# Choice of PSUM bank for the filler matmuls in the tail of the attention phase of a fused attention and mixture-of-experts kernel

A Trainium2 kernel in raw Bass, reviewed for correctness before it was run.

## The reference

~~~python
import numpy as np
import jax
import jax.numpy as jnp
def _softmax(x, axis=-1):
    return jax.nn.softmax(x, axis=axis)
def _gelu(x):
    return jax.nn.gelu(x, approximate=True)
def _silu(x):
    return jax.nn.silu(x)
def _sigmoid(x):
    return jax.nn.sigmoid(x)
def _layernorm(x, axis=-1, eps=1e-05):
    m = jnp.mean(x, axis=axis, keepdims=True)
    v = jnp.var(x, axis=axis, keepdims=True)
    return (x - m) / jnp.sqrt(v + eps)
def _scatter_add(tgt, idx, src, axis=0):
    return tgt.at[idx].add(src)
def _segment_sum(src, seg, n):
    return jax.ops.segment_sum(src, seg, n)
kernel_name = 'mk_seq_preln_d1_jaxref_r8_a2981b'
def setup_inputs(seed: int=0):
    np.random.seed(seed)
    _w = jnp.asarray
    def _L0_attn_setup():
        import jax, jax.numpy as jnp
        import numpy as np
        D_K, D_MODEL, NUM_HEADS = (64, 128, 16)
        def _xavier(key, shape):
            fan_in, fan_out = (shape[-2], shape[-1])
            limit = float(np.sqrt(6.0 / (fan_in + fan_out)))
            return jax.random.uniform(key, shape, jnp.float32, -limit, limit)
        key = jax.random.key(seed)
        kx, kq, kk, kv, ko = jax.random.split(key, 5)
        x = jax.random.normal(kx, (2, 256, D_MODEL), dtype=jnp.float32)
        w_q = _xavier(kq, (NUM_HEADS, D_MODEL, D_K))
        w_k = _xavier(kk, (NUM_HEADS, D_MODEL, D_K))
        w_v = _xavier(kv, (NUM_HEADS, D_MODEL, D_K))
        w_o = _xavier(ko, (NUM_HEADS * D_K, D_MODEL))
        return {'x': x, 'w_q': w_q, 'w_k': w_k, 'w_v': w_v, 'w_o': w_o}
    _L0_attn_in = _L0_attn_setup()
    def _L0_ffn_setup():
        import math
        import jax, jax.numpy as jnp
        import numpy as np
        B, S, D, F, E = (8, 256, 128, 512, 8)
        CAPACITY_FACTOR = 1.0
        key = jax.random.key(seed)
        k1, k2, k3, k4 = jax.random.split(key, 4)
        x = jax.random.normal(k1, (B, S, D), dtype=jnp.float32)
        Wr = jax.random.normal(k2, (D, E), dtype=jnp.float32) * (1.0 / math.sqrt(D))
        W1 = jax.random.normal(k3, (E, D, F), dtype=jnp.float32) * (1.0 / math.sqrt(D))
        W2 = jax.random.normal(k4, (E, F, D), dtype=jnp.float32) * (1.0 / math.sqrt(F))
        return {'x': x, 'Wr': Wr, 'W1': W1, 'W2': W2}
    _L0_ffn_in = _L0_ffn_setup()
    _d = {'L0_attn_x': _L0_attn_in['x'], 'L0_attn_w_q': _L0_attn_in['w_q'], 'L0_attn_w_k': _L0_attn_in['w_k'], 'L0_attn_w_v': _L0_attn_in['w_v'], 'L0_attn_w_o': _L0_attn_in['w_o'], 'L0_ffn_Wr': _L0_ffn_in['Wr'], 'L0_ffn_W1': _L0_ffn_in['W1'], 'L0_ffn_W2': _L0_ffn_in['W2']}
    _x0 = _d['L0_attn_x']
    _d['L0_attn_x'] = jax.random.normal(jax.random.fold_in(jax.random.key(seed), 1), (4, 1024, 128), dtype=_x0.dtype)
    del _x0
    return _d
def reference(L0_attn_x, L0_attn_w_q, L0_attn_w_k, L0_attn_w_v, L0_attn_w_o, L0_ffn_Wr, L0_ffn_W1, L0_ffn_W2):
    def _L0_attn_ref(x, w_q, w_k, w_v, w_o):
        import jax, jax.numpy as jnp
        import numpy as np
        D_K, D_MODEL, NUM_HEADS = (64, 128, 16)
        def _xavier(key, shape):
            fan_in, fan_out = (shape[-2], shape[-1])
            limit = float(np.sqrt(6.0 / (fan_in + fan_out)))
            return jax.random.uniform(key, shape, jnp.float32, -limit, limit)
        scale = 1.0 / jnp.sqrt(jnp.asarray(D_K, dtype=jnp.float32))
        q = jnp.einsum('bsd,hdk->bhsk', x, w_q)
        k = jnp.einsum('bsd,hdk->bhsk', x, w_k)
        v = jnp.einsum('bsd,hdk->bhsk', x, w_v)
        scores = jnp.einsum('bhqk,bhmk->bhqm', q, k) * scale
        weights = jax.nn.softmax(scores, axis=-1)
        z = jnp.einsum('bhqm,bhmk->bhqk', weights, v)
        b, h, s, dk = z.shape
        z = jnp.transpose(z, (0, 2, 1, 3)).reshape(b, s, h * dk)
        z = jnp.einsum('bse,ed->bsd', z, w_o)
        return x + z
    def _L0_ffn_ref(x, Wr, W1, W2):
        import math
        import jax, jax.numpy as jnp
        import numpy as np
        B, S, D, F, E = (8, 256, 128, 512, 8)
        CAPACITY_FACTOR = 1.0
        b, s, d = x.shape
        t = b * s
        cap = max(math.ceil(t * CAPACITY_FACTOR / E), 1)
        xf = x.reshape(t, d)
        probs = jax.nn.softmax(xf.astype(jnp.float32) @ Wr, axis=-1)
        eidx = jnp.argmax(probs, axis=-1)
        p_tok = jnp.take_along_axis(probs, eidx[:, None], axis=1)[:, 0]
        onehot = jax.nn.one_hot(eidx, E, dtype=jnp.int32)
        rank_all = jnp.cumsum(onehot, axis=0) - onehot
        rank = jnp.take_along_axis(rank_all, eidx[:, None], axis=1)[:, 0]
        keep = rank < cap
        slot = jnp.where(keep, rank, cap)
        dispatch = jnp.zeros((E, cap + 1), dtype=jnp.int32).at[eidx, slot].set(jnp.arange(t, dtype=jnp.int32))
        valid = jnp.zeros((E, cap + 1), dtype=bool).at[eidx, slot].set(keep)
        dispatch = dispatch[:, :cap]
        valid = valid[:, :cap]
        xe = xf[dispatch]
        h = jnp.maximum(jnp.einsum('ecd,edf->ecf', xe, W1), 0.0)
        ye = jnp.einsum('ecf,efd->ecd', h, W2)
        pe = p_tok[dispatch]
        ye = ye * (pe * valid.astype(ye.dtype))[:, :, None]
        y = jnp.zeros((t, d), dtype=x.dtype).at[dispatch.reshape(-1)].add(ye.reshape(E * cap, d).astype(x.dtype))
        return y.reshape(b, s, d)
    x = L0_attn_x
    x = x + _L0_attn_ref(_layernorm(x, axis=-1), L0_attn_w_q, L0_attn_w_k, L0_attn_w_v, L0_attn_w_o)
    x = x + _L0_ffn_ref(_layernorm(x, axis=-1), L0_ffn_Wr, L0_ffn_W1, L0_ffn_W2)
    return x
_drawn_inputs = setup_inputs
def setup_inputs(seed=0):
    import zlib
    import numpy as np
    out = dict(_drawn_inputs(seed))
    spreads = {}
    factors = {}
    for name, (base, spread) in spreads.items():
        noise = np.random.default_rng([zlib.crc32(name.encode()), seed]).standard_normal(out[name].shape)
        drawn = base * np.exp(spread * noise) if base else spread * noise
        out[name] = jnp.asarray(drawn.astype(out[name].dtype))
    for name, factor in factors.items():
        out[name] = (out[name] * factor).astype(out[name].dtype)
    return out
~~~

## The kernel before

This version failed with a data race:

~~~text
PsumBankConflict: PSUM bank conflict (core 0): DVE READ(ps_w) and the earlier PE WRITE(ps_w) both use PSUM bank 3, partitions 0-31, and nothing orders them: the earlier instruction is PE instruction #5333 and engine DVE is only synchronized with PE instructions through #5322. Two engines may not access one 2048-byte PSUM bank within the same 32-partition quadrant at the same time, reads included and whether or not their bytes overlap (here partitions 0-127 on PE and 0-127 on DVE): the bank is one single-ported RAM per partition and the hardware does not arbitrate. On trn2 the NEFF runs to completion and NRT reports TRAINIUM_NC_ERROR_TYPE_PSUM_COLLISION (NRT_EXEC_COMPLETED_WITH_ERR, code 1004), a colliding read can return corrupted data and a colliding Activation or DVE write is mostly dropped; measured for every pairing of a PE write, an Activation read or write and a DVE read or write in one block, clean across quadrants and across banks. Order the two with a semaphore wait, or put them on different banks. (neuron-cc's scheduler fences such pairs, in a pass concourse does not run; Tile serializes the accesses to each PSUM bank.)
Prior Instruction I-18883 :  PE Matmult out=[dt.float32@ps_w_set+1536:[[2048, 128], [1, 128]]] in=[dt.float32@ident_set:[[128, 128], [1, 128]], dt.float32@ident_set:[[128, 128], [1, 128]]] start_tensor_calc=True stop_tensor_calc=True tile_size=(128, 128) tile_position=(0, 0) 
[cut]
~~~

Parts that the change does not touch are left out, as marked.

~~~python
from contextlib import ExitStack
import concourse.bass as bass
from concourse import mybir
F32 = mybir.dt.float32
F32R = mybir.dt.float32r
I32 = mybir.dt.int32
U32 = mybir.dt.uint32
BF16 = mybir.dt.bfloat16
ALU = mybir.AluOpType
ACT = mybir.ActivationFunctionType
AX_X = mybir.AxisListType.X
P = 128
HALF = 512
EPS = 1e-5
OCTS = 4
def block_kernel(nc, x_in, w_q, w_k, w_v, w_o, w_r, w_1, w_2, out):
    B, S, D = x_in.shape
    H, _, DK = w_q.shape
    E, _, F = w_1.shape
    T = B * S
    TT = T // P
    QT = S // P
    KT = S // P
    HT = HALF // P
    PAIRS = B * H // 2
    HALVES = 2 * PAIRS
    HP = H // 2
    CAP = -(-T // E)
    FC = F // P
    ST = CAP // P
    SCALE = 1.0 / float(DK) ** 0.5
    KC = DK + 1
    UNITS = 2 * KT
# ... lines 34 to 40 left out
    W = 2 * D + 2
    slots_d = nc.dram_tensor("tokens_by_slot", (E * CAP, W), F32, kind="Internal").ap()
    out_rows = out.rearrange("b s d -> (b s) d")
    with ExitStack() as ctx:
        def sb(name, shape, dt=F32):
            return ctx.enter_context(nc.sbuf_tensor(name, shape, dt))
        def sem(name):
            return ctx.enter_context(nc.semaphore(name))
        x2 = sb("x2", [P, TT * D])
        ring = sb("ring", [P, KT * S])
        ident = sb("ident", [P, P])
        upper = sb("upper", [P, P], BF16)
        ones_b = sb("ones_b", [P, P], BF16)
# ... lines 54 to 66 left out
        with ExitStack() as later:
            def sb_later(name, shape, dt=F32):
                return later.enter_context(nc.sbuf_tensor(name, shape, dt))
# ... lines 70 to 87 left out
        V = [sb(f"V{i}", [P, KT * P]) for i in range(2)]
# ... lines 89 to 95 left out
        XE = min(E, KT * S // (ST * W))
# ... lines 97 to 104 left out
        ps_w = ctx.enter_context(nc.psum_tensor("ps_w", [P, 2 * S], F32))
        ps_m = [ctx.enter_context(nc.psum_tensor(f"ps_m{i}", [P, S], F32)) for i in range(2)]
        ps_s = [ps_w[:, i * HALF:(i + 1) * HALF] for i in range(3)]
        ps_z = ps_w[:, 3 * HALF:4 * HALF]
        ps_v = [[m[:, :] for m in ps_m], [ps_w[:, 0:S], ps_w[:, S:2 * S]]]
        lent_qk, lent_turn = ps_m[1][:, 0:HALF], ps_m[1][:, HALF:S]
# ... lines 111 to 201 left out
        def turn_bank(b, g):
            return ps_s[g] if b == 0 else lent_turn
        def sums_bank(j, h):
            return lent_qk if (j, h) == (LAST, 0) else ps_s[2]
        end_heads = [[[lent_max, lent_turn]] * 2, [[lent_max, lent_turn], ps_s[0:2]]]
        end_sums = [lent_qk, ps_z]
        end_turns = [lent_qk, lent_max]
        def down_bank(e, st):
            if e == E - 1:
                return [lent_out, lent_max, ps_s[2], lent_turn][st][:, 0:P]
            return [ps_z, lent_out][e % 2][:, st * P:(st + 1) * P]
        def qk_bank(j, use):
            return {(1, 0): ps_s[1], (1, 2): lent_turn}.get((j, use), lent_qk)
        first_k = [ps_m[0][:, g * HALF:(g + 1) * HALF] for g in range(2)]
        first_q = [ps_m[1][:, 0:HALF], ps_z]
        first_keys = ring[:, 0:S]
        first_rest_k, first_rest_q = (a[:, :].bitcast(F32R) for a in acc)
        block = ctx.enter_context(nc.Block())
        LAST_BY_PE = 2
        CLEAR_FROM, CLEARED = 3, 2 * P
        LAST = PAIRS - 1
# ... lines 223 to 235 left out
        SPLIT_IN = {0: 0}
# ... lines 237 to 239 left out
        ROUTE_FROM = PAIRS - 9
# ... lines 241 to 244 left out
        ROUTED = [(b, 0, QT) for b in range(B - 1)] + [(B - 1, g * HT, HT) for g in range(2)]
# ... lines 246 to 391 left out
        def _(pool):
            pool.wait_ge(dve_consts, 2)
            pool.affine_select(out=ident[:, :], in_=ident[:, :], compare_op=ALU.is_equal, fill=0.0,
                               base=0, pattern=[[-1, P]], channel_multiplier=1).then_inc(consts, 1)
            pool.affine_select(out=upper[:, :], in_=upper[:, :], compare_op=ALU.is_gt, fill=0.0,
                               base=0, pattern=[[1, P]], channel_multiplier=-1).then_inc(consts, 1)
            pool.iota(iota_e, pattern=[[0, QT], [1, E]], base=0, channel_multiplier=0,
                      allow_small_or_imprecise_dtypes=True).then_inc(consts, 1)
            pool.wait_ge(consts, 3)
            for n in range(4):
# ... lines 402 to 508 left out
        def _(act):
# ... lines 510 to 595 left out
            def copy_z(j, h):
                act.wait_ge(pv_done, 2 * (2 * j + h) + 2)
                if j >= 2:
                    act.wait_ge(wo_done, out_no(j - 2, h))
                act.activation(z[j % 2][h][:, :], ps_z[:, :], ACT.Copy).then_inc(z_copied, 1)
            def copy_sums_out(j, h):
                act.wait_ge(sums_done, sums_no(j, h))
# ... lines 603 to 610 left out
            def unit(j, oct, k):
# ... lines 612 to 616 left out
                act.wait_ge(scores_ready, 2 * UNITS * j + 8 * oct + k + 1)
                act.activation(P_tile(kt, p), ps_s[k % 3][:, :], ACT.Exp, scale=SCALE).then_inc(exp_done, 1)
            def pair(j, par, b):
                nxt = 1 - par
# ... lines 621 to 674 left out
            cast_first(4, first_q[1], queriesA, second_half)
            copy_max(0, 0, ps_s[0])
            copy_v(0, 0, 0, ps_s[2])
            cast_qk(1, 1, 0)
            copy_v(0, 0, 1, ps_s[0])
            in_order(act, pair)
            act.wait_ge(logits_done, B - 1)
# ... lines 682 to 707 left out
            for e in range(E):
# ... lines 709 to 712 left out
                for c in range(1, FC, 2):
                    act.wait_ge(up_done, e * FC + c + 1)
                    act.activation(rT[e % 2][:, c * HALF:(c + 1) * HALF], ps_s[1][:, :],
                                   ACT.Relu).then_inc(relu_done[1], 1)
        @block.vector
        def _(dve):
            dve.memset(ident[:, :], 1.0).then_inc(dve_consts, 1)
            dve.memset(upper[:, :], 1.0).then_inc(dve_consts, 1)
            dve.memset(ones[:, :], 1.0).then_inc(dve_consts, 1)
# ... lines 722 to 897 left out
                for oct in range(OCTS):
                    v = 8 * j + 6 + 2 * oct
                    h, qt = (1, 2) if oct == 0 else (0, 2 * oct - 2) if oct < 3 else (1, 0)
                    if not (last and oct >= 2):
                        vh, vqt = ((1, 1), (1, 3), (0, 1), (0, 3))[oct]
                        reduce_max(v - 1, vh, vqt, 1)
                        reduce_max(v - 1, vh, vqt, 0)
                    if oct == 2 and last:
                        scale_z(j - 1, 1)
                    if oct == 1 and not first:
                        recip(j - 1, 1, 0)
                    if oct == 3 and known(j, LAST - 1):
                        recip(j, 0, 0)
                    if last and oct == 3:
                        end_half(0)
                    if first and oct == 0:
                        low_qk(1, 1)
                        low_first(6, first_q[1], queriesA, [queriesB[0][0], first_rest_q], slice(HALF, S))
                    if oct < 2 and not last:
                        low_qk(j + 1, 2 + oct)
                    if oct >= 2 and not known(j, LAST - 1, LAST):
                        low_qk(j + 2, oct - 2)
                    if outputs(j, oct) is not None:
                        add_out(*outputs(j, oct), lent_out)
                    if oct == 1 and not first:
                        recip(j - 1, 1, 1)
                    if oct == 3 and known(j, LAST - 1):
                        recip(j, 0, 1)
                    if routed(j, "c") is not None and oct == 2:
                        choose(routed(j, "c"), lent_turn)
                    if routed(j, "d") is not None and oct == 0:
                        find_slots(routed(j, "d"), lent_turn)
                    if not (last and oct >= 1):
                        if oct in (1, 3) and not (first and oct == 1):
                            dve.wait_ge(c_turned, 2 * j + (1 if oct == 1 else 2))
                        reduce_max(v, h, qt, 1)
                        reduce_max(v, h, qt, 0)
                    if oct == 0 and j >= 2:
                        scale_z(j - 2, 1)
                    if oct == (0 if last else 3) and not first:
                        scale_z(j - 1, 0)
                    if oct == 1 and not first:
                        recip(j - 1, 1, 2)
                        recip(j - 1, 1, 3)
                    if oct == 3 and known(j, LAST - 1):
                        recip(j, 0, 2)
                        recip(j, 0, 3)
                    if early(j, 1) is not None and oct in (0, 2):
                        first_moments(early(j, 1), oct // 2)
                    if routed(j, "a") is not None and oct in (0, 2):
                        second_moments(routed(j, "a"), oct // 2)
                    if routed(j, "c") is not None and oct == 2:
                        add_totals(routed(j, "c"))
                    if routed(j, "d") is not None and oct == 0:
                        find_shares(routed(j, "d"))
            first_half, second_half = slice(0, HALF), slice(HALF, S)
            low_first(4, first_q[0], queriesA, [queriesB[0][0], first_rest_q], first_half)
            for v in range(4):
                for p in (1, 0):
                    reduce_max(v, 0, v, p, 1 - v % 2)
            for p in (1, 0):
                reduce_max(4, 1, 0, p)
            low_qk(1, 0)
            in_order(dve, pair)
            end_root(0)
            end_root_done(0)
            choose(B - 1, lent_out)
            end_shift(B - 1)
            add_totals(B - 1)
            find_slots(B - 1, lent_out)
            find_shares(B - 1)
            end_half(1)
            end_root(1)
            choose(B, lent_out)
            end_root_done(1)
            end_shift(B)
            find_slots(B, lent_out)
            find_shares(B)
            ps_t = [lent_qk, lent_turn]
            def finish(e):
                if e < E - 1:
                    dve.wait_ge(down_done, e + 1)
                if e >= 2:
                    dve.wait_ge(stored[e % 2], 16 * ST * (e // 2))
                for n in range(ST):
                    if e == E - 1:
                        dve.wait_ge(last_down, n + 1)
                    dve.scalar_tensor_tensor(out=ye[e % 2][:, n * D:(n + 1) * D], in0=down_bank(e, n),
                                             scalar=xe(e)[:, n, 2 * D:2 * D + 1], in1=xe(e)[:, n, D:2 * D],
                                             op0=ALU.mult, op1=ALU.add).then_inc(ye_ready, 1)
            def low_tokens(e):
                dve.wait_ge(xeT_split, e + 1)
                dve.tensor_tensor(xeT_low[e % 2][:, :], ps_t[e % 2], xeT_high[e % 2][:, :].bitcast(F32),
                                  ALU.subtract).then_inc(xeT_ready, 1)
            for e in range(E):
                piece = slice(e * F, (e + 1) * F)
                dve.wait_ge(w1_split, e + 1)
                dve.tensor_tensor(w1_low[:, piece], w1_sb[:, piece], w1_high[:, piece].bitcast(F32),
                                  ALU.subtract).then_inc(w1_ready, 1)
            low_tokens(0)
            for e in range(E):
                if e >= 2:
                    dve.wait_ge(down_done, e - 1)
                for c in range(0, FC, 2):
                    dve.wait_ge(up_done, e * FC + c + 1)
                    dve.tensor_scalar(rT[e % 2][:, c * HALF:(c + 1) * HALF], ps_s[0][:, :], 0.0, None,
                                      ALU.max).then_inc(relu_done[0], 1)
                    if c == 0 and 2 <= e < E - 1:
                        finish(e - 2)
                    if c == 0 and e == E - 1:
                        finish(E - 2)
                if e + 1 < E:
                    low_tokens(e + 1)
                if e == E - 2:
                    finish(E - 3)
            finish(E - 1)
        @block.tensor
        def _(pe):
            pe.wait_ge(consts, 3)
            pe.wait_ge(dve_consts, 4)
            def spin(times):
                for _ in range(times):
                    pe.matmul(ps_z[:, 0:P], ident[:, :], ident[:, :], start=True, stop=True)
            def turn_h(b, g):
                pe.wait_ge(h_ready, 2 * b + g + 1)
                for i in range(HT):
                    mm = pe.transpose(turn_bank(b, g)[:, i * P:(i + 1) * P], h_tok(b)[:, HT * g + i, :], ident[:, :])
                mm.then_inc(h_turned, 1)
            def project_qk(j, par, use, b):
                half, p = divmod(use, 2)
                w, c = slice(p * P, (p + 1) * P), slice(half * HALF, (half + 1) * HALF)
                bank = qk_bank(j, use)
                if known(j, 1):
                    pe.wait_ge(w_loaded[par], 48)
                    mm = pe.matmul(bank, wst[par][:, w], hT[:, c], start=True, stop=True)
                else:
                    pe.wait_ge(w_low_split, j - 1)
                    pe.wait_ge(low_split, 2 * b + half + 1)
                    pe.matmul(bank, w_low[par][:, w], h_high[:, c], start=True, stop=False)
                    pe.matmul(bank, w_high[par][:, w], h_low[:, c], start=False, stop=False)
                    mm = pe.matmul(bank, w_high[par][:, w], h_high[:, c], start=False, stop=True)
                mm.then_inc(qk_done, 1)
            def project_v(j, par, half, b, bank):
                pe.wait_ge(w_loaded[par], 48 * (j // 2) + 48)
                for i in range(HT):
                    t = b * S + half * HALF + i * P
                    mm = pe.matmul(bank[:, i * P:(i + 1) * P], hT[:, t:t + P],
                                   wst[par][:, 4 * DK:6 * DK], start=True, stop=True)
                mm.then_inc(v_done, 1)
            def project_first(w, c, bank):
                pe.wait_ge(w_loaded[0], 48)
                pe.matmul(bank, wst[0][:, w], hT[:, c], start=True, stop=True).then_inc(qk_done, 1)
            def max_scores(v, par, h, qt, banks=0):
                at = h * HALF + qt * P
                if v >= 4:
                    pe.wait_ge(maxed, 2 * v)
                elif v >= 2:
                    pe.wait_ge(maxed, 2 * (v - 1))
                for kh in range(2):
                    for p in (1, 0):
                        r = slice(p * DK, (p + 1) * DK)
                        mm = pe.matmul(ps_v[banks][p][:, kh * HALF:(kh + 1) * HALF], queriesA[par][p][r, at:at + P],
                                       keysA[par][p][r, kh * HALF:(kh + 1) * HALF], start=True, stop=True)
                        if kh == 1:
                            mm.then_inc(m_done[p], 1)
            def highs_placed(j):
                pe.wait_ge(high_placed[0], 128 * j)
                pe.wait_ge(high_placed[1], 112 * j - 48)
                pe.wait_ge(key_direct, j)
            def later_highs_placed(j):
                pe.wait_ge(high_placed[1], 112 * j)
            def operands_placed(j):
                if j == 0:
                    pe.wait_ge(first_placed[0], 16 * 7)
                    pe.wait_ge(first_low, 2)
                    pe.wait_ge(qk_low, 1)
                    pe.wait_ge(keys_filled, 4)
                else:
                    for s in range(2):
                        pe.wait_ge(low_placed[s], 64 * j)
            def turn_max(j, h, bank):
                pe.wait_ge(maxed, 8 * (2 * j + h) + 8)
                pe.transpose(bank[0:2 * HT, 0:P], mxw[h][:, :], ident[:, :]).then_inc(c_turned, 1)
            def scores(j, par, oct, k):
                h, kt, p = oct // 2, 4 * (oct % 2) + k // 2, k % 2
                if k == 0 and oct == 0:
                    operands_placed(j)
                if k == 0 and oct == 2 and j == 0:
                    pe.wait_ge(first_placed[1], 16 * 3)
                if k == 0 and oct % 2 == 0:
                    pe.wait_ge(c_placed, 32 * (2 * j + h) + 32)
                if not (known(j, 0) and oct == 0 and k < 3):
                    if k == 0:
                        pe.wait_ge(exp_done, 2 * UNITS * j + 8 * oct)
                    if k >= 3:
                        pe.wait_ge(exp_done, 2 * UNITS * j + 8 * oct + k - 2)
                c = slice(h * HALF, (h + 1) * HALF)
                t = slice(kt * P, (kt + 1) * P)
                pe.matmul(ps_s[k % 3][:, :], keysA[par][p][:, t], queriesA[par][p][:, c], start=True, stop=False)
                pe.matmul(ps_s[k % 3][:, :], keysB[par][p][:, t], queriesB[par][p][:, c], start=False,
                          stop=True).then_inc(scores_ready, 1)
            def values(j, par, oct):
                h = oct // 2
                if oct == 0:
                    pe.wait_ge(v_copied, 2 * j + 2)
                if oct == 0 and j == 0:
                    pe.wait_ge(first_low, 4)
                if oct % 2 == 0 and not (known(j, 0) and oct == 0):
                    pe.wait_ge(z_copied, 2 * j + h)
                for i in range(4):
                    kt = 4 * (oct % 2) + i
                    pe.wait_ge(exp_done, 2 * UNITS * j + 8 * oct + 2 * i + 2)
                    for p in range(2):
                        mm = pe.matmul(ps_z[p * DK:(p + 1) * DK, :],
                                       V[par][:, kt * P + p * DK:kt * P + (p + 1) * DK], P_tile(kt, p),
                                       start=(kt == 0), stop=(kt == KT - 1))
                mm.then_inc(pv_done, 1)
            def sums_by_pe(j, h, tiles):
                for kt in tiles:
                    for p in range(2):
                        pe.matmul(sums_bank(j, h)[p * DK:(p + 1) * DK, :], ones[:, :], P_tile(kt, p),
                                  start=(kt == KT - LAST_BY_PE), stop=False)
            def softmax_sums(j, h, by_pe=0):
                bank = sums_bank(j, h)
                pe.wait_ge(summed, 7 * (2 * j + h) + 7 - by_pe)
                if joint(j):
                    for p in range(2):
                        for half in range(2):
                            at = p * DK + half * DK // 2
                            mm = pe.matmul(bank[at:at + DK // 2, :], ones[:, 0:DK // 2],
                                           acc[half][:, p * HALF:(p + 1) * HALF], start=True, stop=True)
                    mm.then_inc(sums_done, 1)
                    return
                for p in range(2):
                    mm = pe.matmul(bank[p * DK:(p + 1) * DK, :], ones[:, :], acc[h][:, p * HALF:(p + 1) * HALF],
                                   start=(by_pe == 0), stop=True)
                mm.then_inc(sums_done, 1)
            def project_out(j, h, bank):
                pe.wait_ge(wo_loaded[j % 3], 16 * (j // 3) + 16)
                pe.wait_ge(z_ready, 2 * j + h + 1)
                if known(j, LAST - 2, LAST - 1) and (j, h) != (LAST - 2, 0):
                    pe.wait_ge(wo_added, out_no(j, h) - 1)
                for i in range(HT):
                    mm = pe.matmul(bank[:, i * P:(i + 1) * P], z[j % 2][h][:, i * P:(i + 1) * P], wo[j % 3][:, :],
                                   start=True, stop=True)
                mm.then_inc(wo_done, 1)
            def turn_h2(b, g):
                pe.wait_ge(h2_ready, 2 * b + g + 1)
                for i in range(HT):
                    mm = pe.transpose(lent_turn[:, i * P:(i + 1) * P], rows[b % 2][:, HT * g + i, 0:D], ident[:, :])
                mm.then_inc(h2_turned, 1)
            def make_logits(u, bank, tiles):
# ... lines 1150 to 1157 left out
                for t in tiles:
                    mm = pe.matmul(bank[:, t * E:(t + 1) * E], h2T[:, (t0 + t) * P:(t0 + t + 1) * P], wr[:, :],
                                   start=True, stop=True)
                if tiles[-1] == nt - 1:
                    mm.then_inc(logits_done, 1)
            def end_turn_sums(h):
# ... lines 1164 to 1166 left out
                for i in range(HT):
                    mm = pe.transpose(end_sums[h][:, i * P:(i + 1) * P], sums[:, i * P:(i + 1) * P], ident[:, :])
                mm.then_inc(sums_turned, 1)
            def end_project(h, tiles):
                pe.wait_ge(wo_loaded[LAST % 3], 16 * (LAST // 3) + 16)
                pe.wait_ge(z_copied, 2 * LAST + h + 1)
                for i in tiles:
                    for p in range(2):
                        r = slice(p * DK, (p + 1) * DK)
                        mm = pe.matmul(end_heads[h][i // 2][p][:, i * P:(i + 1) * P], z[LAST % 2][h][r, i * P:(i + 1) * P], wo[LAST % 3][r, :],
                                       start=True, stop=True)
                    mm.then_inc(end_out, 1)
            def end_turn(h, k):
# ... lines 1180 to 1182 left out
                for i in range(2):
                    mm = pe.transpose(end_turns[k][:, i * P:(i + 1) * P],
                                      rows[(B - 1) % 2][:, h * HT + 2 * k + i, 0:D], ident[:, :])
                mm.then_inc(end_turned, 1)
            def count_ranks(u, bank):
# ... lines 1188 to 1190 left out
                if u > 0:
                    pe.wait_ge(totals_ready, u)
                pe.matmul(bank[:, 0:nt * E], upper[:, :], hot_of(u), start=True, stop=False, skip_group_check=True)
                for t in range(nt - 1):
                    one = hot_of(u)[:, t * E:(t + 1) * E].rearrange("p (o e) -> p o e", o=1)
                    mm = pe.matmul(made[:, t + 1:nt, :], ones_b[:, :], one.to_broadcast([P, nt - 1 - t, E]),
                                   start=False, stop=(u == 0 and t == nt - 2), skip_group_check=True)
                for w in range(u):
                    mm = pe.matmul(made, ones_b[:, :], totals[:, w:w + 1, :].to_broadcast([P, nt, E]),
                                   start=False, stop=(w == u - 1), skip_group_check=True)
                mm.then_inc(ranks_done, 1)
            def pair(j, par, b):
# ... lines 1203 to 1205 left out
                for oct in range(OCTS):
# ... lines 1207 to 1213 left out
                            pe.wait_ge(sums_copied, sums_no(j, 0))
                        scores(j, par, oct, k)
                    if not last and oct < 2:
                        pe.wait_ge(maxed, all_out - 1)
                        project_qk(j + 1, nxt, 1 if first and oct == 0 else 2 + oct, next_b)
                    if oct >= 2 and not known(j, LAST - 1, LAST):
                        pe.wait_ge(maxed, all_out - 1)
                        project_qk(j + 2, par, oct - 2, second_b)
                    if last and oct == 3:
                        end_turn_sums(0)
                        end_project(0, range(HT))
                    if c is not None and oct == 2:
                        pe.wait_ge(maxed, all_out - 1)
                        make_logits(c, lent_turn, range(0, HT))
                    scores(j, par, oct, 3)
                    scores(j, par, oct, 4)
                    if not (last and oct >= 2):
                        pe.wait_ge(maxed, all_out)
                    if not last and oct in (0, 2):
                        project_v(j + 1, nxt, oct // 2, next_b, lent_out)
                    if outputs(j, oct) is not None:
                        project_out(*outputs(j, oct), lent_out)
                    if first and oct == 0:
                        project_qk(1, 1, 2, 0)
                    if turn is not None:
                        turn_h(*turn)
                    if c is not None and oct < 2:
                        turn_h2(c, oct)
                    if c is not None and oct == 2:
                        make_logits(c, lent_turn, range(HT, QT))
                    if routed(j, "d") is not None and oct == 0:
                        count_ranks(routed(j, "d"), lent_turn)
                    if oct == 1:
                        turn_max(j, 1, lent_max)
                    if not last and oct == 3:
                        turn_max(j + 1, 0, lent_max)
                    for k in range(5, 8):
                        scores(j, par, oct, k)
                    v = 8 * j + 6 + 2 * oct
                    visits = not (last and oct >= 1)
                    if visits:
                        if not last and oct < 2:
                            pe.wait_ge(qk_low, 4 * j + 3 + oct)
                        if oct >= 2 and not known(j, LAST - 1, LAST):
                            pe.wait_ge(qk_low, 4 * (j + 1) + oct - 1)
                        if not last and oct in (0, 2):
                            pe.wait_ge(v_copied, 2 * (j + 1) + oct // 2 + 1)
                        if outputs(j, oct) is not None:
                            pe.wait_ge(wo_added, out_no(*outputs(j, oct)))
                        if turn is not None:
                            pe.wait_ge(hT_ready, 2 * turn[0] + turn[1] + 1)
                        if c is not None and oct < 2:
                            pe.wait_ge(h2T_ready, 2 * c + oct + 1)
                        if c is not None and oct == 2:
                            pe.wait_ge(onehot_ready, c + 1)
                        if routed(j, "d") is not None and oct == 0:
                            pe.wait_ge(ranks_read, routed(j, "d") + 1)
                        if oct in (1, 3):
                            pe.wait_ge(c_copied, 2 * j + 2 + oct // 2)
                        if oct == 1:
                            highs_placed(j + 1)
                        if oct == 3:
                            later_highs_placed(j + 1)
                    def visit(v, second):
                        if oct == 0:
                            max_scores(v, par, 1, 2 + second)
                        elif oct < 3:
                            max_scores(v, nxt, 0, 2 * oct - 2 + second)
                        else:
                            max_scores(v, nxt, 1, second)
                    if visits:
                        visit(v, 0)
                    values(j, par, oct)
                    if last and oct == 3:
                        end_turn(0, 0)
                        end_turn(0, 1)
                    if oct == 0 and not first:
                        softmax_sums(j - 1, 1)
                    if oct == 2 and not joint(j):
                        softmax_sums(j, 0)
                    if visits:
                        visit(v + 1, 1)
            spin(16)
            for g in range(2):
                turn_h(0, g)
            first_half, second_half = slice(0, HALF), slice(HALF, S)
            pe.wait_ge(hT_ready, 1)
            project_first(slice(P, 2 * P), first_half, first_k[0])
            pe.wait_ge(hT_ready, 2)
            project_first(slice(P, 2 * P), second_half, first_k[1])
            project_first(slice(0, P), first_half, first_q[0])
            pe.wait_ge(first_cast, 6)
            max_scores(0, 0, 0, 0, 1)
            pe.wait_ge(first_low, 2)
            pe.wait_ge(first_copied, 2)
            max_scores(1, 0, 0, 1)
            for v in range(2, 4):
                max_scores(v, 0, 0, v, 1 - v % 2)
            pe.wait_ge(maxed, 6)
            project_first(slice(0, P), second_half, first_q[1])
            project_v(0, 0, 0, 0, ps_s[2])
            turn_max(0, 0, ps_s[0])
            pe.wait_ge(first_cast, 8)
            max_scores(4, 0, 1, 0)
            project_qk(1, 1, 0, 0)
            pe.wait_ge(c_copied, 1)
            project_v(0, 0, 1, 0, ps_s[0])
            max_scores(5, 0, 1, 1)
            pe.wait_ge(v_copied, 2)
            in_order(pe, pair)
            sums_by_pe(LAST, 1, range(KT - LAST_BY_PE, KT - 1))
            pe.wait_ge(wo_added, 2 * LAST)
            make_logits(B - 1, lent_out, range(HT))
            sums_by_pe(LAST, 1, range(KT - 1, KT))
            count_ranks(B - 1, lent_out)
            softmax_sums(LAST, 1, LAST_BY_PE)
            pe.wait_ge(end_copied, 2)
            end_project(1, range(2))
            end_turn_sums(1)
            end_project(1, range(2, HT))
            spin(12)
            for k in range(2):
                end_turn(1, k)
                make_logits(B, lent_out, range(2 * k, 2 * k + 2))
            count_ranks(B, lent_out)
            spin(32)
            for n in range(HT, QT):
                pe.wait_ge(scattered[B - 1], 16 * n + 16)
                spin(8)
            spin(14)
            ps_t = [lent_qk, lent_turn]
            def turn_tokens(e):
                pe.wait_ge(xe_loaded[e % XE], 16 * (e // XE + 1))
                if e >= 2:
                    pe.wait_ge(xeT_ready, e - 1)
                for i in range(ST):
                    mm = pe.transpose(ps_t[e % 2][:, i * P:(i + 1) * P], xe(e)[:, i, 0:D], ident[:, :])
                mm.then_inc(xe_turned, 1)
            def down(e):
                if e >= 2:
                    pe.wait_ge(ye_ready, ST * (e - 1))
                for i in range(2):
                    pe.wait_ge(relu_done[i], FC // 2 * (e + 1))
                for st in range(ST):
                    for c in range(FC):
                        mm = pe.matmul(down_bank(e, st),
                                       rT[e % 2][:, c * HALF + st * P:c * HALF + (st + 1) * P],
                                       w2_sb[:, (c * E + e) * D:(c * E + e + 1) * D], start=(c == 0), stop=(c == FC - 1))
                    if e == E - 1:
                        mm.then_inc(last_down, 1)
                if e < E - 1:
                    mm.then_inc(down_done, 1)
            pe.wait_ge(w1_ready, E)
            pe.wait_ge(w2_loaded, 16 * FC)
            turn_tokens(0)
            for e in range(E):
                if e + 1 < E:
                    turn_tokens(e + 1)
                pe.wait_ge(xeT_ready, e + 1)
                for c in range(FC):
                    n = e * FC + c
                    if n >= 2:
                        pe.wait_ge(relu_done[n % 2], n // 2)
                    w = slice(e * F + c * P, e * F + (c + 1) * P)
                    pe.matmul(ps_s[n % 2][:, :], w1_low[:, w], xeT_high[e % 2][:, :], start=True, stop=False)
                    pe.matmul(ps_s[n % 2][:, :], w1_high[:, w], xeT_low[e % 2][:, :], start=False, stop=False)
                    pe.matmul(ps_s[n % 2][:, :], w1_high[:, w], xeT_high[e % 2][:, :], start=False,
                              stop=True).then_inc(up_done, 1)
                if 1 <= e < E - 1:
                    down(e - 1)
                if e == E - 2:
                    down(E - 2)
            down(E - 1)
_INS = ["L0_attn_x", "L0_attn_w_q", "L0_attn_w_k", "L0_attn_w_v", "L0_attn_w_o", "L0_ffn_Wr", "L0_ffn_W1", "L0_ffn_W2"]
def kernel(**inputs):
    import numpy as _np
    import concourse.bacc as _bacc
    from concourse import mybir as _mybir
    from concourse.bass_utils import run_bass_kernel_spmd as _run
    nc = _bacc.Bacc("TRN2", target_bir_lowering=False, num_devices=1)
    arrays, args = {}, []
    for name in _INS:
        a = _np.ascontiguousarray(inputs[name])
        arrays[f"in_{name}"] = a
        args.append(nc.dram_tensor(f"in_{name}", a.shape, _mybir.dt.from_np(a.dtype), kind="ExternalInput").ap())
    shape = inputs["L0_attn_x"].shape
    args.append(nc.dram_tensor("out_0", shape, _mybir.dt.float32, kind="ExternalOutput").ap())
    block_kernel(nc, *args)
    r = _run(nc, [arrays], core_ids=[0])
    return r.results[0]["out_0"]
~~~

## The change

The tensor engine issues filler matmuls of the identity so that its clock stays up while it waits for other engines. The change gives `spin` a bank argument. The twelve fillers after the last output projection now go to `ps_s[2]`, so `ps_z` keeps the transposed softmax sums for the vector engine to read. All other fillers stay on `ps_z`.

~~~diff
--- before.py
+++ after.py
@@ -1014,11 +1014,11 @@
         @block.tensor
         def _(pe):
             pe.wait_ge(consts, 3)
             pe.wait_ge(dve_consts, 4)
-            def spin(times):
+            def spin(times, bank=ps_z):
                 for _ in range(times):
-                    pe.matmul(ps_z[:, 0:P], ident[:, :], ident[:, :], start=True, stop=True)
+                    pe.matmul(bank[:, 0:P], ident[:, :], ident[:, :], start=True, stop=True)
             def turn_h(b, g):
                 pe.wait_ge(h_ready, 2 * b + g + 1)
                 for i in range(HT):
                     mm = pe.transpose(turn_bank(b, g)[:, i * P:(i + 1) * P], h_tok(b)[:, HT * g + i, :], ident[:, :])
@@ -1330,9 +1330,9 @@
             pe.wait_ge(end_copied, 2)
             end_project(1, range(2))
             end_turn_sums(1)
             end_project(1, range(2, HT))
-            spin(12)
+            spin(12, ps_s[2])
             for k in range(2):
                 end_turn(1, k)
                 make_logits(B, lent_out, range(2 * k, 2 * k + 2))
             count_ranks(B, lent_out)
~~~

## The check

The check is the build for the chip, then a run in the instruction-level simulator with its race detector on. The run must end, and the outputs must be finite and agree with the reference within bounds. The ways it can end:

A. it passes
B. a data race: two accesses to the same memory (SBUF, PSUM or DRAM) that nothing orders, a PSUM bank conflict among them
C. a semaphore race: a wait that different increments can meet, or an increment or clear that is not ordered with a wait and can change what the wait sees
D. deadlock or hang: instructions wait on each other for ever, whether the build finds the cycle, the simulator stops, or the run times out
E. NaN or inf turns up in an output or on the way
F. wrong values: finite, but they differ from the reference by more than the check allows
G. a read of memory that was never written or still holds another tile's data, or an access out of bounds
H. the build refuses the kernel: no space, an operand or instruction that the hardware rules do not allow, or a check of the builder such as low-precision accumulation
I. the chip stops the program with an error

## The review, before the run

**Old conflict, bank 3.** `end_sums = [lent_qk, ps_z]`, so `end_turn_sums(1)` transposes the last sums into `ps_z`. DVE reads them after `sums_turned`. The old `spin(12)` wrote that bank a few instructions later with no wait. The message fits: DVE is synchronized through #5322, plausibly the last transpose. Four projection matmuls follow, so #5333 lies among the twelve fillers whether or not the two waits are counted. With those fillers gone from `ps_z`, nothing here writes bank 3 after the transposes until `spin(32)`.

**Bank 2, the new target.** This place deserves the least trust. `ps_s[2]` is columns 1024 to 1535 of `ps_w`, exactly one bank.
- Its last writers are `sums_by_pe(LAST, 1, ...)` and `softmax_sums(LAST, 1, LAST_BY_PE)`, since `sums_bank(LAST, 1)` is `ps_s[2]`.
- Its reader is the copy to SBUF, `copy_sums_out` on ACT.
- `end_turn_sums(1)` precedes the fillers and transposes `sums[:, i * P:(i + 1) * P]` for four tiles, which is all 512 columns of that copy. The copy must therefore be finished before PE gets there.
- The wait itself is in lines left out. However, the old run passed those transposes without a reported race on `sums`, which supports its presence.
- The exponentials of the last scores also read bank 2. `values` waits for `exp_done` up to `2 * UNITS * j + 8 * oct + 8` before the sums are written.

**Other work during the fillers.** `end_heads[1]` is `[[lent_max, lent_turn], ps_s[0:2]]`. Tiles 0 and 1 use `lent_max` and `lent_turn`; tiles 2 and 3 use banks 0 and 1. DVE may read all of these and bank 3 while PE writes bank 2. The Trainium skill, in "PSUM — Partial Sum Buffer", says that accesses to different banks do not collide.

**Later use of bank 2.** The expert up projections use `ps_s[n % 2]`, banks 0 and 1. Bank 2 returns only in `down_bank(E - 1, 2)`, written by the same engine with `start=(c == 0)`. DVE reads it after `dve.wait_ge(last_down, n + 1)`.

**Accumulation state.** The sums group ends with `stop=True` in `softmax_sums` before the fillers. A filler has `start=True, stop=True`; clearing written-bits in bank 2 hurts no open group. The identity it leaves behind is never read.

**Remaining fillers on bank 3.** `spin(32)` follows `end_turn(1, k)`, `make_logits(B, ...)` and `count_ranks(B, lent_out)`. Ranks for unit `B` need the one-hot rows from `choose(B, lent_out)`, which DVE issues after `end_half(1)` and `end_root(1)`. The DVE read of the transposed sums in `ps_z` is therefore behind that point. ACT's read of `ps_z` in `copy_z(LAST, 1)` is covered by `pe.wait_ge(z_copied, 2 * LAST + h + 1)` in `end_project(1, range(2))`, before the transposes overwrite the bank.

**Shared `lent_out`.** `find_slots(B - 1, lent_out)` precedes `end_half(1)` on DVE. The rows that `end_turn(1, 0)` transposes come from `end_half(1)`, so the ranks are read before `make_logits(B, lent_out)` overwrites that bank.

**Semaphores and hangs.** The change adds no wait or increment and keeps the instruction count, so no count shifts. One older place remains doubtful. The loop `pe.wait_ge(scattered[B - 1], 16 * n + 16)` waits at 80, 96, 112 and 128, and several scatters could share that semaphore. It only paces fillers, but a strict check could object. The old run may not have reached it.

**Build and values.** `ps_s[2]` and `ps_z` are both 512-column slices of `ps_w`, so `bank[:, 0:P]` has the same shape and dtype as before. The default argument is bound after `ps_z` exists. Operands remain the fp32 identity, and no value in the data path changes.

The remaining risk is a fault after the old stopping point, or a second reader of `ps_s[2]` in the omitted lines.

A 0.82, B 0.09, C 0.03, D 0.01, E 0.005, F 0.025, G 0.01, H 0.005, I 0.005

Forecast: A

## The result

The version failed with a semaphore race.

~~~text
SemaphoreRace: PE (I-18949) waits for semaphore $189 scattered3 >= 80, which can be met by Pool (I-3583) (incremented it to 16), Pool (I-3586) (incremented it to 32), Pool (I-3589) (incremented it to 48), Pool (I-3592) (incremented it to 64), Pool (I-3599) (incremented it to 80) and also by Pool (I-3592) (incremented it to 64), Pool (I-3599) (incremented it to 80), Pool (I-3602) (incremented it to 96), Pool (I-3605) (incremented it to 112), Pool (I-3608) (incremented it to 128): on hardware the wait may pass after either.
~~~

## The repair

A later version passed the same check. Against the failing version:

~~~diff
--- before.py
+++ after.py
@@ -1330,23 +1330,21 @@
             pe.wait_ge(end_copied, 2)
             end_project(1, range(2))
             end_turn_sums(1)
             end_project(1, range(2, HT))
             spin(12, ps_s[2])
             for k in range(2):
                 end_turn(1, k)
                 make_logits(B, lent_out, range(2 * k, 2 * k + 2))
             count_ranks(B, lent_out)
-            spin(32)
-            for n in range(HT, QT):
-                pe.wait_ge(scattered[B - 1], 16 * n + 16)
-                spin(8)
-            spin(14)
+            spin(64)
+            pe.wait_ge(scattered[B - 1], 16 * QT)
+            spin(20)
             ps_t = [lent_qk, lent_turn]
             def turn_tokens(e):
                 pe.wait_ge(xe_loaded[e % XE], 16 * (e // XE + 1))
                 if e >= 2:
                     pe.wait_ge(xeT_ready, e - 1)
                 for i in range(ST):
                     mm = pe.transpose(ps_t[e % 2][:, i * P:(i + 1) * P], xe(e)[:, i, 0:D], ident[:, :])
                 mm.then_inc(xe_turned, 1)
             def down(e):
~~~

## Why

**The fault.** The lines at fault are in the tensor engine's tail, and the change did not touch them:

`for n in range(HT, QT):`
`    pe.wait_ge(scattered[B - 1], 16 * n + 16)`
`    spin(8)`

Here B is 4 and S is 1024, so QT is 8, HT is 4 and the semaphore is `scattered[3]`. The loop waits at 80, 96, 112 and 128. The message names `scattered3 >= 80`, which is the first trip, n = 4: 16 * 4 + 16 = 80.

**The arithmetic.** Across its two lists the tool names eight Pool instructions that increment this semaphore, 16 each: I-3583, I-3586, I-3589, I-3592, I-3599, I-3602, I-3605 and I-3608. The last one reaches 128, which is 16 * QT. The wait at 80 needs five increments of 16.

The first list is the five earliest instructions. The second is the five latest, I-3592 to I-3608. Both sum to 80, and the tool found nothing that makes the first set complete before the others. The value 80 therefore does not say which scatters have finished. The same reasoning applies to 96 (six of eight) and 112 (seven of eight), though the tool stopped at the first. Only 128 is unambiguous, because it needs all eight.

**Why it appeared now.** The loop is identical in the version before the change. That version was reported for the bank conflict on `ps_w`, at a filler earlier in the tail. Moving `spin(12)` to `ps_s[2]` took that conflict away and the run reached the loop. The bank change did not cause the race.

**The repair.** `spin(32)`, the loop and `spin(14)` become `spin(64)`, one `pe.wait_ge(scattered[B - 1], 16 * QT)` and `spin(20)`.
- Removing the waits at 80, 96 and 112 removes the race. Each was a partial count of eight DMAs on one semaphore.
- The remaining wait, at 128, can be met only by the full set. This is a cure and does not merely silence the check: the wait now has one meaning.
- The filler counts have nothing to do with the race. Before there were 32 + 4 * 8 + 14 = 78 fillers, and after there are 84. The totals are close; no timing is shown.
- `spin(12, ps_s[2])` stays as it was, and the later version passes with it. The check raised nothing against the bank choice.

**What the evidence does not settle.** The Pool lines that issue the scatters are among those left out; that they are DMAs is read from the increments of 16 and the semaphore's name. The numbers jump from I-3592 to I-3599, which fits two half-units of four tiles each, as in the last two entries of `ROUTED`, but the printed code does not show it. A semaphore for each scatter would also give staged waits one meaning; that is not run.

## On a chip

The ambiguity is real on a chip: the Trainium skill's "DMA: Bandwidth & Descriptors" says a count short of the full one, reached by several DMAs in flight on one semaphore, does not tell which data has landed. In the code shown the early waits gate only `spin(8)`, whose identity products nobody reads, and `turn_tokens` waits on `xe_loaded` for its data, so the likely effect is filler timing and not wrong values. No chip run is shown.

## The review in hindsight

The review named the cause and then chose another letter. It wrote that the loop "waits at 80, 96, 112 and 128, and several scatters could share that semaphore", and dismissed it with "It only paces fillers, but a strict check could object." It gave C 0.03.

That dismissal answers whether values can go wrong, which is case F. Case C includes any wait that different increments can meet, whatever the wait protects. No printed line closed that question.

The printed lines already pointed to the answer. The threshold `16 * n + 16`, with n running up to QT - 1, reads as one increment of 16 per tile on one semaphore. At n = 4 that asks for five of eight. The last two entries of `ROUTED` put both halves of batch B - 1 under one batch index. The scatters themselves are in lines left out, so their number and ordering could not be confirmed, but the doubt deserved far more than 0.03.

The review also noted "The old run may not have reached it". That meant the old run was no evidence in the loop's favour, and it should have raised the weight on C.

Its reading of banks 2 and 3 held up: the repaired version passes with `spin(12, ps_s[2])` unchanged.

## What to carry to other kernels

When several DMAs increment one semaphore and nothing orders their completion, only the full count identifies what has landed; a wait at a partial count can be met by different sets. Check this even where the wait only paces filler work, because the race check does not ask what the wait protects. After a change that removes an earlier failure, treat all code behind the old stopping point as unchecked, including lines the change did not touch.
